# A change to a kernel

A Trainium2 kernel in raw Bass. Each change is traced through the code before it is run; then its result is given, and at the end why.

## The inputs

From the reference program:

~~~python
kernel_name = 'mk_seq_postln_d1_jaxref_r4_a786d5'
_drawn_inputs = setup_inputs
def setup_inputs(seed: int=0):
    np.random.seed(seed)
    _w = jnp.asarray
    def _L0_attn_setup():
        import jax, jax.numpy as jnp
        import numpy as np
        B, N, E, H = (2, 512, 256, 16)
        D = E // H
        LN_EPS = 1e-05
        key = jax.random.key(seed)
        k1, k2 = jax.random.split(key)
        x = jax.random.normal(k1, (B, N, E), dtype=jnp.float32)
        gamma = jnp.ones((E,), dtype=jnp.float32)
        beta = jnp.zeros((E,), dtype=jnp.float32)
        w_qkv = jax.random.normal(k2, (3 * E, E), dtype=jnp.float32) * E ** (-0.5)
        return {'x': x, 'gamma': gamma, 'beta': beta, 'w_qkv': w_qkv}
    _L0_attn_in = _L0_attn_setup()
    def _L0_ffn_setup():
        import jax, jax.numpy as jnp
        import numpy as np
        D_IN, D_HID = (256, 1024)
        def _ternary(key, shape):
            return jax.random.randint(key, shape, -1, 2).astype(jnp.float32)
        def _tlin(x, w, s):
            return jnp.einsum('bsi,oi->bso', x, w) * s
        key = jax.random.key(seed)
        ks = jax.random.split(key, 12)
        inv = lambda fan: 1.0 / np.sqrt(fan).astype(np.float32)
        return {'x': jax.random.normal(ks[0], (4, 512, D_IN), dtype=jnp.float32), 'w1_w': _ternary(ks[1], (D_HID, D_IN)), 'w1_s': jax.random.uniform(ks[2], (D_HID,), dtype=jnp.float32) * inv(D_IN), 'w2_w': _ternary(ks[3], (D_HID, D_IN)), 'w2_s': jax.random.uniform(ks[4], (D_HID,), dtype=jnp.float32) * inv(D_IN), 'h1_w': _ternary(ks[5], (D_HID, D_HID)), 'h1_s': jax.random.uniform(ks[6], (D_HID,), dtype=jnp.float32) * inv(D_HID), 'h2_w': _ternary(ks[7], (D_HID, D_HID)), 'h2_s': jax.random.uniform(ks[8], (D_HID,), dtype=jnp.float32) * inv(D_HID), 'w3_w': _ternary(ks[9], (D_IN, D_HID)), 'w3_s': jax.random.uniform(ks[10], (D_IN,), dtype=jnp.float32) * inv(D_HID)}
    _L0_ffn_in = _L0_ffn_setup()
    _d = {'L0_attn_x': _L0_attn_in['x'], 'L0_attn_gamma': _L0_attn_in['gamma'], 'L0_attn_beta': _L0_attn_in['beta'], 'L0_attn_w_qkv': _L0_attn_in['w_qkv'], 'L0_ffn_w1_w': _L0_ffn_in['w1_w'], 'L0_ffn_w1_s': _L0_ffn_in['w1_s'], 'L0_ffn_w2_w': _L0_ffn_in['w2_w'], 'L0_ffn_w2_s': _L0_ffn_in['w2_s'], 'L0_ffn_h1_w': _L0_ffn_in['h1_w'], 'L0_ffn_h1_s': _L0_ffn_in['h1_s'], 'L0_ffn_h2_w': _L0_ffn_in['h2_w'], 'L0_ffn_h2_s': _L0_ffn_in['h2_s'], 'L0_ffn_w3_w': _L0_ffn_in['w3_w'], 'L0_ffn_w3_s': _L0_ffn_in['w3_s']}
    _x0 = _d['L0_attn_x']
    _d['L0_attn_x'] = jax.random.normal(jax.random.fold_in(jax.random.key(seed), 1), (1, 4096, 256), dtype=_x0.dtype)
    del _x0
    return _d
def setup_inputs(seed=0):
    import zlib
    import numpy as np
    out = dict(_drawn_inputs(seed))
    spreads = {'L0_attn_gamma': (1.0, 0.2), 'L0_attn_beta': (0.0, 0.1)}
    factors = {'L0_ffn_w1_w': 8.0,
     'L0_ffn_w1_s': 8.0,
     'L0_ffn_w2_w': 8.0,
     'L0_ffn_w2_s': 8.0,
     'L0_ffn_h1_w': 8.0,
     'L0_ffn_h1_s': 8.0,
     'L0_ffn_h2_w': 8.0,
     'L0_ffn_h2_s': 8.0,
     'L0_ffn_w3_w': 8.0,
     'L0_ffn_w3_s': 8.0}
    for name, (base, spread) in spreads.items():
        noise = np.random.default_rng([zlib.crc32(name.encode()), seed]).standard_normal(out[name].shape)
        drawn = base * np.exp(spread * noise) if base else spread * noise
        out[name] = jnp.asarray(drawn.astype(out[name].dtype))
    for name, factor in factors.items():
        out[name] = (out[name] * factor).astype(out[name].dtype)
    return out
~~~

## The kernel

This version passes the check below. Parts that the changes do not touch are left out, as marked.

~~~python
import concourse.bass as bass
from concourse import mybir
from contextlib import ExitStack
fp32 = mybir.dt.float32
fp32r = mybir.dt.float32r
bf16 = mybir.dt.bfloat16
int32 = mybir.dt.int32
ALU = mybir.AluOpType
ACT = mybir.ActivationFunctionType
AX = mybir.AxisListType
S, E, H, FF = 4096, 256, 16, 1024
D = E // H
P = 128
EC, FC = E // P, FF // P
QB = 512
NJ = S // QB
TI = QB // P
G, GH = 4, 4
GE = GH * D
LOW_BITS = 12
WC = 2048
EPS = 1e-5
MASK = -1e30
# ... lines 24 to 30 stand in the diff
    return TI * (j + 1)
TBASE = [sum(tiles_of(i) for i in range(j)) for j in range(NJ + 1)]
NT = TBASE[NJ]
def max_unit(j, n):
    h, rest = divmod(n, TI * (j + 1))
    i, c = divmod(rest, j + 1)
    return h, i, c, QB if c < j else P * (i + 1)
# ... lines 38 to 43 stand in the diff
        self.base = {J: sum(units_of(i) for i in maxima if i < J) for J in maxima}
        ahead = [(J, n) for J in maxima for n in range(units_of(J))]
        self.work, at = {}, 0
        for j in steps:
            for t in range(tiles_of(j)):
                self.work[j, t] = ([], [])
        for j in steps:
            T = tiles_of(j)
            goal = min(len(ahead), sum(1 for J, _ in ahead if J <= j + 1) + LEAD[j])
            first = NEXT_MAX_AT if j == NJ - 1 else 0
            begin, stop = at, T - STOP[j]
            for t in range(T):
                upto = begin + (goal - begin) * max(0, min(t + 1, stop) - first) // (stop - first)
                self.work[j, t][0].extend(ahead[at:upto])
                for J, n in ahead[at:upto]:
                    if n == units_of(J) - 1:
                        self.work[j, t][1].append(("max", J))
                if t == ACC_AT and j > 0:
                    self.work[j, t][1].append(("acc", j - 1))
                for J, where in preps.items():
                    if where == (j, t):
# ... lines 65 to 93 stand in the diff
        return self.prep_count(J) if self.steps else 1
    def max_count(self, J):
        return 1 + self.maxima.index(J)
ACC_AT = 1
LEAD = [21, 12, 8, 8, 14, 8, 0, GH * TI * 3]
STOP = [0, 0, 0, 0, 0, 0, 2, 0]
NEXT_MAX_AT = 19
WITHIN = {J: (J - 3, {3: 0, 4: 6, 5: 4, 6: 2, 7: 3}[J]) for J in range(3, NJ)}
START_ORDER = [("qk", NEXT), ("stat", 3), ("qk", NEXT + 1), ("norm", 3), ("qk", NEXT + 2), ("stat", 4), ("norm", 4),
               ("v", NEXT), ("stat", 5), ("norm", 5), ("v", NEXT + 1), ("stat", 6), ("norm", 6), ("v", NEXT + 2),
               ("stat", 7), ("norm", 7), ("max", NEXT), ("max", NEXT + 1)]
STAGED = 3
STAGING = slice(4 * QB, (4 + STAGED) * QB)
STAGED_HEADS = (1, 2)
START = Plan([], {NEXT: None, NEXT + 1: None, NEXT + 2: None}, [NEXT, NEXT + 1])
GROUP = Plan(range(NJ), {**WITHIN, NEXT: (NJ - 1, 4), NEXT + 1: (NJ - 1, 14), NEXT + 2: (NJ - 1, 22)},
             list(range(2, NEXT + 2)))
LAST = Plan(range(NJ), WITHIN, list(range(2, NJ)))
def block_kernel(nc, x, gamma, beta, wqkv, w1, s1, w2, s2, h1w, h1s, h2w, h2s, w3, s3, out):
    with ExitStack() as ctx:
        def sb(name, shape, dt=fp32):
            return ctx.enter_context(nc.sbuf_tensor(name, shape, dt))
# ... lines 116 to 118 left out
        QS = sb("QS", [P, NQ, GH, QB], fp32r)
        early = [QS[:, n, :, :].rearrange("p h q -> p (h q)").rearrange("p (c f) -> p c f", c=w.shape[0] // P)
                 for n, w in enumerate((w1, w2, w3))]
        early_load = [ctx.enter_context(nc.semaphore(f"early_load{n}")) for n in range(3)]
        low_bits = sb("low_bits", [1, 1], int32)
        banks = [ctx.enter_context(nc.psum_tensor(f"bank{i}", [P, 512], fp32)) for i in range(8)]
        with ExitStack() as own:
            def sba(name, shape, dt=fp32):
                return own.enter_context(nc.sbuf_tensor(name, shape, dt))
            xnT = sba("xnT", [P, EC, S])
            KS = sba("KS", [P, GH, S], fp32r)
            V = sba("V", [P, S // P, GH, VW])
            qscale = sba("qscale", [P, 1])
            mask = sba("mask", [P, P], bf16)
            ident16 = sba("ident16", [P, P], bf16)
            PR = sba("PR", [P, NPB, GH, QB])
            norm = Normaliser(nc, own, xres, ident, eps, xnT, PR, banks)
            norm.begin(nc, x, gamma, beta, V, qscale, mask, ident16)
            attend(nc, norm, PR, wqkv, xres, ident, xnT, KS, QS, V, qscale, mask, ident16, banks,
                   (w1, w2, h1w, h2w, w3), low_bits, tuple(zip(early, (w1, w2, w3), early_load)))
        inexact = nc.values_load(low_bits[0:1, 0:1], min_val=0, max_val=2 ** LOW_BITS - 1)
        with nc.If(inexact == 0):
            nc.all_engine_barrier()
            feed_forward_exact(nc, w1, s1, w2, s2, h1w, h1s, h2w, h2s, w3, s3, out, xres, ident, eps, banks,
                               QS, early, early_load)
        with nc.Else():
            nc.all_engine_barrier()
            feed_forward(nc, w1, s1, w2, s2, h1w, h1s, h2w, h2s, w3, s3, out, xres, ident, eps, banks)
def clear(nc, sems):
    for s in sems:
        nc.gpsimd.sem_clear(s)
    nc.all_engine_barrier()
class Normaliser:
    FIRST = 3
    RING = 3
    def __init__(self, nc, ctx, xres, ident, eps, xnT, PR, banks):
        def sem(name):
            return ctx.enter_context(nc.semaphore(name))
        def sb(name, shape, dt=fp32):
            return ctx.enter_context(nc.sbuf_tensor(name, shape, dt))
        self.xres, self.ident, self.eps, self.xnT, self.banks = xres, ident, eps, xnT, banks
        self.xn = PR[:, 0, :, :].rearrange("p h q -> p (h q)").rearrange("p (s i e) -> p s i e", s=2, i=TI)
        self.gb = sb("gb", [P, 2, EC])
        self.stats = sb("stats", [P, TI, 6])
        self.mv = sb("mv", [P, TI, 2])
        self.std = sb("std", [P, TI, 1])
        self.rstd = sb("rstd", [P, TI, 1])
        self.const_load = sem("const_load")
        self.x_load = [sem(f"x_load{c}") for c in range(NJ)]
        self.zeroed = sem("zeroed")
        self.consts = sem("consts")
# ... lines 170 to 175 left out
        self.xnt_ready = sem("xnt_ready")
        self.xnt_done = sem("xnt_done")
# ... lines 178 to 181 left out
        dve.wait_ge(self.stat_done, 2 * TI * c + TI)
        for i in range(TI):
            dve.bn_aggr(self.mv[:, i, :], self.stats[:, i, :]).then_inc(self.stat_done, 1)
    def scale(self, dve, c):
        dve.wait_ge(self.std_done, c + 1)
        dve.reciprocal(self.rstd[:, :, :], self.std[:, :, :]).then_inc(self.rstd_done, 1)
        dve.wait_ge(self.rstd_done, c + 1)
        if c >= 2:
            dve.wait_ge(self.xnt_ready, EC * (c - 1))
        for i in range(TI):
            dve.tensor_scalar(self.xn[:, c % 2, i, :], self.xres[:, TI * c + i, :], self.mv[:, i, 0:1],
                              self.rstd[:, i, :], ALU.subtract, ALU.mult).then_inc(self.xn_done, 1)
    def deviation(self, act, c):
        act.wait_ge(self.stat_done, 2 * TI * (c + 1))
        act.activation(self.std[:, :, :], self.mv[:, :, 1:2], ACT.Sqrt, bias=self.eps[:, :]).then_inc(self.std_done, 1)
    def bank(self, c, f):
        return self.banks[(EC * c + f) % self.RING]
    def transpose(self, pe, c):
        pe.wait_ge(self.xn_done, TI * (c + 1))
        for f in range(EC):
            if EC * c + f >= self.RING:
                pe.wait_ge(self.xnt_done, EC * c + f - self.RING + 1)
            for i in range(TI):
                last = pe.transpose(self.bank(c, f)[:, P * i:P * (i + 1)],
                                    self.xn[:, c % 2, i, P * f:P * (f + 1)], self.ident[:, :])
            last.then_inc(self.xnt_ready, 1)
    def copy(self, act, c):
        for f in range(EC):
            act.wait_ge(self.xnt_ready, EC * c + f + 1)
            act.activation(self.xnT[:, f, QB * c:QB * (c + 1)], self.bank(c, f)[:, :], ACT.Identity,
                           scale=self.gb[:, 0, f:f + 1], bias=self.gb[:, 1, f:f + 1]).then_inc(self.xnt_done, 1)
    def fill(self, pool, KS, QS, stacked, staging, staged_heads):
        pool.memset(QS[ROWS:P, :, :, :].bitcast(fp32), 0.0).then_inc(self.filled, 1)
        parts = [KS[ROWS:P, h:h + 1, :] for h in range(GH) if h not in staged_heads]
        parts += [KS[ROWS:P, h:h + 1, 0:staging.start] for h in staged_heads]
        parts += [KS[ROWS:P, h:h + 1, staging.stop:S] for h in staged_heads]
        for n, part in enumerate(parts):
            pool.wait_ge(self.filled, n + 1)
            pool.memset(part.bitcast(fp32), 1.0).then_inc(self.filled, 1)
        pool.wait_ge(stacked, 16 * 32)
        for n, h in enumerate(staged_heads):
            pool.wait_ge(self.filled, len(parts) + n + 1)
            pool.memset(KS[ROWS:P, h:h + 1, staging].bitcast(fp32), 1.0).then_inc(self.filled, 1)
    def begin(self, nc, x, gamma, beta, V, qscale, mask, ident16):
        ident, eps, zeroed, consts = self.ident, self.eps, self.zeroed, self.consts
        with ExitStack() as ctx:
            block = ctx.enter_context(nc.Block())
            @block.sync
            def _(sp):
                sp.dma_start(self.gb[:, 0, :], gamma).then_inc(self.const_load, 16)
                sp.dma_start(self.gb[:, 1, :], beta).then_inc(self.const_load, 16)
                for c in range(NJ):
                    sp.dma_start(self.xres[:, TI * c:TI * (c + 1), :],
                                 x[0, QB * c:QB * (c + 1), :].rearrange("(t p) e -> p t e", p=P))\
                      .then_inc(self.x_load[c], 16)
            @block.gpsimd
            def _(pool):
                pool.memset(ident[:, :], 0.0).then_inc(zeroed, 1)
                pool.memset(mask[:, :], 0.0).then_inc(zeroed, 1)
# ... lines 241 to 245 left out
                pool.affine_select(out=mask[:, :], in_=mask[:, :], compare_op=ALU.is_ge, fill=MASK, base=0,
# ... lines 247 to 262 left out
            def _(dve):
# ... lines 264 to 267 left out
                dve.tensor_copy(ident16[:, :], ident[:, :]).then_inc(self.cast_done, 1)
# ... lines 269 to 273 left out
def attend(nc, norm, PR, wqkv, xres, ident, xnT, KS, QS, V, qscale, mask, ident16, banks, ff_weights, low_bits, early):
    with ExitStack() as ctx:
        sems = []
        def sem(name):
            sems.append(ctx.enter_context(nc.semaphore(name)))
            return sems[-1]
        def sb(name, shape, dt=fp32):
            return ctx.enter_context(nc.sbuf_tensor(name, shape, dt))
        wg = sb("wg", [P, EC, 3 * GE])
        qk_hi = sb("qk_hi", [P, QB], fp32r)
        qk_lo = sb("qk_lo", [P, QB], fp32r)
        acc_sb = sb("acc_sb", [P, QB])
        pm = sb("pm", [P, GH * TI, NJ])
        rowmax = sb("rowmax", [P, GH * TI])
        mneg = sb("mneg", [P, 2, GH * TI], fp32r)
        mrow = sb("mrow", [2 * GH * TI, P], fp32r)
        recip = sb("recip", [P, TI, GH, 1])
        attn = sb("attn", [P, TI, GH, D])
        low_row = sb("low_row", [1, P])
        low_part = sb("low_part", [P, 1])
# ... lines 294 to 300 stand in the diff
        lo_done = sem("lo_done")
        stacked = sem("stacked")
        v_ready = sem("v_ready")
        v_done = sem("v_done")
        mx_ready = sem("mx_ready")
        mx_done = sem("mx_done")
        rowmax_done = sem("rowmax_done")
        mneg_hi = sem("mneg_hi")
        mneg_done = sem("mneg_done")
        mt_ready = sem("mt_ready")
        mrow_done = sem("mrow_done")
        max_stacked = sem("max_stacked")
        st_ready = sem("st_ready")
        exp_done = sem("exp_done")
        av_done = sem("av_done")
        acc_done = sem("acc_done")
        at_ready = sem("at_ready")
        recip_done = sem("recip_done")
        attn_done = sem("attn_done")
        res_done = sem("res_done")
        first_chunk = sem("first_chunk")
        chunk_load = [sem(f"chunk_load{i}") for i in range(2)]
        or_done = sem("or_done")
# ... lines 324 to 334 stand in the diff
        def hi_part(plan, J):
            return staged(plan, J, STAGED_HEADS[0], qk_hi)
        def lo_part(plan, J):
            return staged(plan, J, STAGED_HEADS[1], qk_lo)
        def ring_bank(plan, *use):
            return RING[plan.bank[use]]
        def tile_count(j, t):
            return TBASE[j] + t + 1
        def weight_chunks():
            for w in ff_weights:
                r = WC // w.shape[1]
                for at in range(0, w.shape[0], P * r):
                    yield w[at:at + P * r, :].rearrange("(p r) f -> p (r f)", r=r).bitcast(int32)
        n_chunks = len(list(weight_chunks()))
        def program(g, plan):
            block = ctx_g.enter_context(nc.Block())
            @block.sync
            def _(sp):
                def load_weights():
                    if NJ - 1 in plan.preps:
                        sp.wait_ge(v_ready, plan.prep_count(NJ - 1))
                    sp.dma_start(wg[:, :, :], wqkv[bass.ds(g + 1, 1), :, :].rearrange("o p (c f) -> p (o c) f", c=EC))\
                      .then_inc(wg_load, 16)
                def stack(j, part, rows_q, rows_k, count=1):
                    for r in rows_q:
                        for h in range(GH):
                            sp.dma_start(QS[r * D:(r + 1) * D, j % NQ:j % NQ + count, h, :].bitcast(fp32),
                                         part[h * D:(h + 1) * D, :].bitcast(fp32)
                                         .rearrange("p (c q) -> p c q", c=count)).then_inc(stacked, 16)
                    for r in rows_k:
                        for h in range(GH):
                            sp.dma_start(KS[r * D:(r + 1) * D, h, QB * j:QB * (j + count)].bitcast(fp32),
                                         part[GE + h * D:GE + (h + 1) * D, :].bitcast(fp32)).then_inc(stacked, 16)
                def stack_block(J):
                    sp.wait_ge(hi_done, plan.prep_count(J))
                    stack(J % NJ, qk_hi, (0, 2), (0, 1))
                    sp.wait_ge(lo_done, plan.prep_count(J))
                    stack(J % NJ, qk_lo, (1, 3), (2, 3))
                def stack_max(J):
                    j = J % NJ
                    sp.wait_ge(mrow_done, plan.max_count(J))
                    for part in range(2):
                        sp.dma_start(QS[MROW + part:MROW + part + 1, j % NQ, :, :].bitcast(fp32),
                                     mrow[part * GH * TI:(part + 1) * GH * TI, :].bitcast(fp32)).then_inc(max_stacked, 16)
                if not plan.steps:
                    load_weights()
                    sp.wait_ge(hi_done, STAGED)
                    stack(0, KS[:, STAGED_HEADS[0], STAGING], (0, 2), (0, 1), STAGED)
                    sp.wait_ge(lo_done, STAGED)
                    stack(0, KS[:, STAGED_HEADS[1], STAGING], (1, 3), (2, 3), STAGED)
                    for J in plan.maxima:
                        stack_max(J)
                for j in plan.steps:
                    for t in range(tiles_of(j)):
                        if (j, t) == (NJ - 3, 0) and NEXT in plan.preps:
                            load_weights()
                        for kind, J in plan.work[j, t][1]:
                            if kind == "qk":
                                stack_block(J)
                            if kind == "max":
                                stack_max(J)
                if plan is LAST:
                    sp.wait_ge(v_ready, plan.prep_count(NJ - 1))
                    for n, chunk in enumerate(weight_chunks()):
# ... lines 399 to 411 left out
            def _(pool):
                if not plan.steps:
                    norm.fill(pool, KS, QS, stacked, STAGING, STAGED_HEADS)
                if plan is LAST:
                    pool.wait_ge(st_ready, st_count(NJ - 1, 0, 0))
# ... lines 417 to 421 left out
            def _(act):
                def high_part(J):
                    count = plan.prep_count(J)
                    act.wait_ge(qk_ready, count)
                    if plan.steps and count > 1:
                        act.wait_ge(stacked, 16 * 32 * (count - 1))
                    act.activation(hi_part(plan, J), ring_bank(plan, "qk", J)[:, :], ACT.Copy, scale=qscale[:, :]).then_inc(hi_done, 1)
                def copy_v(J):
                    j, count = J % NJ, plan.prep_count(J)
                    act.wait_ge(v_ready, count)
                    act.activation(V[:, TI * j:TI * (j + 1), :, 0:D],
                                   ring_bank(plan, "v", J)[:, 0:TI * GE].rearrange("p (i h d) -> p i h d", i=TI, h=GH),
                                   ACT.Copy).then_inc(v_done, 1)
                def copy_max(J):
                    count = plan.max_count(J)
                    act.wait_ge(mt_ready, count)
                    if count > 1:
                        act.wait_ge(max_stacked, 32 * (count - 1))
                    act.activation(mrow[:, :], ring_bank(plan, "max", J)[0:2 * GH * TI, 0:P], ACT.Copy).then_inc(mrow_done, 1)
                def copy_acc(j):
# ... lines 442 to 444 left out
                    act.activation(acc_sb[:, :], ACC[:, :], ACT.Copy).then_inc(acc_done, 1)
                if not plan.steps:
                    for kind, J in START_ORDER:
                        if kind == "stat":
                            norm.deviation(act, J)
                        if kind == "norm":
                            norm.copy(act, J)
                        if kind == "qk":
                            high_part(J)
                        if kind == "v":
                            copy_v(J)
                        if kind == "max":
                            copy_max(J)
                for j in plan.steps:
                    for t in range(tiles_of(j)):
                        off = max(0, P * (t - TI * j))
                        for h in range(GH):
# ... lines 462 to 468 stand in the diff
                        for kind, J in plan.work[j, t][1]:
                            if kind != "acc":
                                {"qk": high_part, "v": copy_v, "max": copy_max}[kind](J)
                if plan.steps:
                    copy_acc(NJ - 1)
            @block.vector
            def _(dve):
                def split(J):
                    count = plan.prep_count(J)
                    dve.wait_ge(hi_done, count)
                    if plan.steps and count > 1:
                        dve.wait_ge(stacked, 16 * 32 * (count - 1))
                    dve.scalar_tensor_tensor(out=lo_part(plan, J), in0=ring_bank(plan, "qk", J)[:, :], scalar=qscale[:, :],
                                             in1=hi_part(plan, J).bitcast(fp32), op0=ALU.mult, op1=ALU.subtract)\
                       .then_inc(lo_done, 1)
                def maximum(J, n):
                    h, i, c, width = max_unit(J % NJ, n)
                    v = plan.base[J] + n
                    dve.wait_ge(mx_ready, v + 1)
                    dve.reduce_max(pm[:, h * TI + i, c:c + 1], ring_bank(plan, "unit", J, n)[:, 0:width], AX.X)\
                       .then_inc(mx_done, 1)
                def row_maximum(J):
                    j, count = J % NJ, plan.max_count(J)
                    dve.wait_ge(mx_done, plan.base[J] + units_of(J))
                    dve.tensor_reduce(rowmax[:, :], pm[:, :, 0:j + 1], axis=AX.X, op=ALU.max).then_inc(rowmax_done, 1)
                    dve.wait_ge(rowmax_done, count)
                    if count > 1:
                        dve.wait_ge(mt_ready, count - 1)
                    dve.tensor_scalar(mneg[:, 0, :], rowmax[:, :], -1.0, None, ALU.mult).then_inc(mneg_hi, 1)
                    dve.wait_ge(mneg_hi, count)
# ... lines 499 to 501 left out
                def attention_out(j):
                    dve.wait_ge(at_ready, j + 1)
                    sums = ring_bank(plan, "acc", j)[:, :].rearrange("p (i h w) -> p i h w", i=TI, h=GH)
                    dve.reciprocal(recip[:, :, :, :], sums[:, :, :, D:D + 1]).then_inc(recip_done, 1)
                    dve.wait_ge(recip_done, j + 1)
                    dve.tensor_tensor(attn[:, :, :, :], sums[:, :, :, 0:D],
                                      recip[:, :, :, :].broadcast_to([P, TI, GH, D]), ALU.mult).then_inc(attn_done, 1)
# ... lines 509 to 528 left out
                if not plan.steps:
                    for kind, J in START_ORDER:
                        if kind == "stat":
                            norm.statistics(dve, J)
                        if kind == "norm":
                            norm.scale(dve, J)
                        if kind == "qk":
                            split(J)
                        if kind == "max":
                            for n in range(units_of(J)):
                                maximum(J, n)
                            row_maximum(J)
                for j in plan.steps:
                    for t in range(tiles_of(j)):
                        units, passes = plan.work[j, t]
                        for J, n in units:
                            maximum(J, n)
                            if n == units_of(J) - 1:
                                row_maximum(J)
                        for kind, J in passes:
                            if kind == "acc":
                                attention_out(J)
                            if kind == "qk":
                                split(J)
                if plan is LAST:
                    test_weights()
                if plan.steps:
                    attention_out(NJ - 1)
# ... lines 557 to 566 stand in the diff
                        pe.wait_ge(lo_done, plan.prep_count(j))
                    if kind == "v":
                        pe.wait_ge(v_done, plan.prep_count(j))
                    if kind == "max":
                        pe.wait_ge(mrow_done, plan.max_count(j))
                    if kind == "acc":
                        pe.wait_ge(attn_done, j + 1)
                def project_qk(J):
                    j = J % NJ
                    if J == NEXT:
                        pe.wait_ge(wg_load, 16)
                    ring_free("qk", J)
                    for c in range(EC):
                        last = pe.matmul(ring_bank(plan, "qk", J)[:, :], wg[:, c, 0:2 * GE], xnT[:, c, QB * j:QB * (j + 1)],
                                         start=(c == 0), stop=(c == EC - 1))
                    last.then_inc(qk_ready, 1)
                def project_v(J):
                    j = J % NJ
                    ring_free("v", J)
                    for i in range(TI):
                        at = QB * j + P * i
                        for c in range(EC):
                            last = pe.matmul(ring_bank(plan, "v", J)[:, GE * i:GE * (i + 1)], xnT[:, c, at:at + P],
                                             wg[:, c, 2 * GE:3 * GE], start=(c == 0), stop=(c == EC - 1))
                    last.then_inc(v_ready, 1)
                def maximum(J, n):
                    j = J % NJ
# ... lines 594 to 597 left out
                    ring_free("unit", J, n)
                    diagonal = c == j
                    bank = ring_bank(plan, "unit", J, n)
                    last = pe.matmul(bank[:, 0:width], QS[0:MROW, j % NQ, h, P * i:P * (i + 1)],
                                     KS[0:MROW, h, QB * c:QB * c + width], start=True, stop=not diagonal)
                    if diagonal:
                        last = pe.matmul(bank[:, width - P:width], ident16[:, :], mask[:, :],
                                         start=False, stop=True)
                    last.then_inc(mx_ready, 1)
                def transpose_max(J):
                    ring_free("max", J)
                    pe.wait_ge(mneg_done, plan.max_count(J))
                    pe.transpose(ring_bank(plan, "max", J)[0:2 * GH * TI, 0:P], mneg[:, :, :].rearrange("p a n -> p (a n)").bitcast(fp32),
                                 ident[:, :]).then_inc(mt_ready, 1)
                def score(j, t, h):
# ... lines 613 to 630 stand in the diff
                    off = max(0, P * (t - TI * j))
                    if t == 0:
                        if j >= 1:
                            pe.wait_ge(acc_done, j)
                        if j in plan.preps:
                            pe.wait_ge(v_done, plan.prep_count(j))
                    pe.wait_ge(exp_done, st_count(j, t, GH - 1))
                    for h in range(GH):
                        last = pe.matmul(ACC[VW * h:VW * (h + 1), off:QB], V[:, t, h, :], PR[:, t % NPB, h, off:QB],
                                         start=(t == 0), stop=(t == tiles_of(j) - 1))
                    last.then_inc(av_done, 1)
                def transpose_acc(j):
                    ring_free("acc", j)
                    pe.wait_ge(acc_done, j + 1)
                    for i in range(TI):
                        last = pe.transpose(ring_bank(plan, "acc", j)[:, P * i:P * (i + 1)], acc_sb[:, P * i:P * (i + 1)], ident[:, :])
                    last.then_inc(at_ready, 1)
                if not plan.steps:
                    for kind, J in START_ORDER:
                        if kind == "norm":
                            norm.transpose(pe, J)
                        if kind == "qk":
                            project_qk(J)
                        if kind == "v":
                            project_v(J)
                        if kind == "max":
                            if J == NEXT:
                                pe.wait_ge(norm.filled, 1 + GH + len(STAGED_HEADS))
                            for n in range(units_of(J)):
                                maximum(J, n)
                            transpose_max(J)
                last_tile = None
                for j in plan.steps:
                    for t in range(tiles_of(j)):
# ... lines 665 to 671 stand in the diff
                        last_tile = j, t
                        for kind, J in passes:
                            {"qk": project_qk, "v": project_v, "max": transpose_max, "acc": transpose_acc}[kind](J)
                if plan.steps:
                    product(*last_tile)
                    transpose_acc(NJ - 1)
        with ExitStack() as ctx_g:
            program(-1, START)
        clear(nc, sems)
        with nc.Fori(0, G - 1) as g:
            with ExitStack() as ctx_g:
                program(g, GROUP)
            clear(nc, sems)
        with ExitStack() as ctx_g:
            program(G - 1, LAST)
def feed_forward_exact(nc, w1, s1, w2, s2, h1w, h1s, h2w, h2s, w3, s3, out, xres, ident, eps, banks,
                       QS, early, early_load):
    with ExitStack() as ctx:
        sems = []
        def sem(name, kept=False):
            s = ctx.enter_context(nc.semaphore("e_" + name))
            if not kept:
                sems.append(s)
            return s
        def sb(name, shape, dt=fp32):
            return ctx.enter_context(nc.sbuf_tensor("e_" + name, shape, dt))
        NB = 4
        NR, NTMP = 6, 4
        RING, TB = banks[0:NR], banks[6:8]
# ... lines 701 to 709 left out
        hid = sb("hid", [P, 2, 2, FC, QB], fp32r)
        tmp = sb("tmp", [P, NTMP, QB])
# ... lines 712 to 744 left out
        def unit(T, n):
            return UNITS * T + n
        def program(b):
            block = ctx_b.enter_context(nc.Block())
            @block.sync
            def _(sp):
                for v, s in enumerate((s1, s2, h1s, h2s)):
# ... lines 752 to 763 left out
            def _(act):
# ... lines 765 to 770 left out
                def copy_x1T(T):
                    for f in range(EC):
                        act.wait_ge(x1t_ready, EC * T + f + 1)
                        act.activation(x1T[:, 0, f, :], TB[f][:, :], ACT.Copy).then_inc(x1t_hi, 1)
                def gated_hi(T, o):
                    act.wait_ge(glu_done, FC * T + o + 1)
                    act.activation(hid[:, T % 2, 0, o, :], tmp[:, unit(T, o) % NTMP, :], ACT.Copy).then_inc(hi_done, 1)
# ... lines 778 to 783 left out
                for T in range(NB):
                    for o in range(FC):
                        act.wait_ge(glu_ready, FC * T + o + 1)
                        tmp_free(unit(T, o))
                        act.activation(tmp[:, unit(T, o) % NTMP, :], RING[2 * (o % 3)][:, :], ACT.Silu,
# ... lines 789 to 792 left out
                    for n in range(2 * FC):
                        u = unit(T, FC + n)
                        act.wait_ge(hid_ready, 2 * FC * T + n + 1)
                        tmp_free(u)
                        act.activation(tmp[:, u % NTMP, :], RING[(4 + n) % NR][:, :], ACT.Gelu,
# ... lines 798 to 807 left out
            def _(dve):
# ... lines 809 to 830 left out
                def x1T_low(T):
                    for f in range(EC):
                        dve.wait_ge(x1t_hi, EC * T + f + 1)
# ... lines 834 to 839 left out
                def y_read(T):
                    if T > 0:
                        dve.wait_ge(stored, 16 * T)
                    for i in range(TI):
                        dve.wait_ge(y_ready, TI * T + i + 1)
                        dve.tensor_tensor(y[:, i, :], RING[2 + i][:, 0:E], s3_sb[:, :], ALU.mult).then_inc(y_done, 1)
# ... lines 846 to 856 left out
                def y_normalise(T):
# ... lines 858 to 860 left out
                    for i in range(TI):
                        last = dve.tensor_scalar(y[:, i, :], y[:, i, :], ymv[:, i, 0:1], yrstd[:, i, :],
                                                 ALU.subtract, ALU.mult)
                    last.then_inc(o_done, 1)
                def y_last():
                    T = NB - 1
                    dve.wait_ge(stored, 16 * T)
                    for i in range(TI):
                        dve.wait_ge(y_ready, TI * T + i + 1)
                        dve.tensor_tensor(y[:, i, :], RING[2 + i][:, 0:E], s3_sb[:, :], ALU.mult).then_inc(y_done, 1)
# ... lines 871 to 881 left out
                for T in range(NB):
                    if T > 0:
                        y_read(T - 1)
                    for o in range(FC):
                        u = unit(T, o)
                        dve.wait_ge(silu_done, FC * T + o + 1)
                        dve.scalar_tensor_tensor(out=tmp[:, u % NTMP, :], in0=RING[2 * (o % 3) + 1][:, :],
# ... lines 889 to 892 left out
                    low_part(unit(T, FC - 1), T % 2, FC - 1)
                    if T > 0:
                        y_statistics(T - 1)
                    for n in range(2 * FC):
                        u = unit(T, FC + n)
# ... lines 898 to 912 left out
            def _(pe):
                def transpose_x1(T):
                    pe.wait_ge(x1_done, TI * (T + 1))
                    for f in range(EC):
                        for i in range(TI):
                            last = pe.transpose(TB[f][:, P * i:P * (i + 1)], y[:, i, P * f:P * (f + 1)], ident[:, :])
                        last.then_inc(x1t_ready, 1)
# ... lines 920 to 922 left out
                for T in range(NB):
                    for o in range(FC):
# ... lines 925 to 928 left out
                        for w, at in ((w1_sb, 0), (w2_sb, 1)):
                            for c in range(EC):
                                if o == 0 and at == 0:
                                    pe.wait_ge(x1t_lo, EC * T + c + 1)
                                for part in range(2):
                                    last = pe.matmul(RING[2 * (o % 3) + at][:, :], w[:, c, P * o:P * (o + 1)],
                                                     x1T[:, part, c, :], start=(c == 0 and part == 0),
                                                     stop=(c == EC - 1 and part == 1))
                        last.then_inc(glu_ready, 1)
                    for n in range(2 * FC):
# ... lines 939 to 946 left out
                        for c in range(FC):
                            if o == 0:
                                pe.wait_ge(parts_done, unit(T, FC * layer) + c + 1)
                            for part in range(2):
                                last = pe.matmul(RING[(4 + n) % NR][:, :], w[:, c, P * o:P * (o + 1)],
                                                 hid[:, (T + layer) % 2, part, c, :], start=(c == 0 and part == 0),
                                                 stop=(c == FC - 1 and part == 1))
                        last.then_inc(hid_ready, 1)
# ... lines 955 to 957 left out
                    order = [(i, c) for c in range(FC) for i in range(TI)]
                    if T == NB - 1:
                        order = sorted(order)
                    for i, c in order:
                        if i == 0:
                            pe.wait_ge(parts_done, unit(T, 2 * FC) + c + 1)
                        for part in range(2):
                            last = pe.matmul(RING[2 + i][:, 0:E], hid[:, T % 2, part, c, P * i:P * (i + 1)],
                                             w3_sb[:, c, :], start=(c == 0 and part == 0),
                                             stop=(c == FC - 1 and part == 1))
                        if c == FC - 1:
                            last.then_inc(y_ready, 1)
        out_v = out.rearrange("o (b t p) e -> b p (o t) e", p=P, t=TI)
        with nc.Fori(0, NJ // NB) as b:
# ... lines 972 to 974 left out
def feed_forward(nc, w1, s1, w2, s2, h1w, h1s, h2w, h2s, w3, s3, out, xres, ident, eps, banks):
    with ExitStack() as ctx:
        sems = []
        def sem(name, kept=False):
            s = ctx.enter_context(nc.semaphore(name))
            if not kept:
                sems.append(s)
            return s
        def sb(name, shape, dt=fp32):
            return ctx.enter_context(nc.sbuf_tensor(name, shape, dt))
        NB = 1
        w1_sb = sb("w1_sb", [P, EC, FF])
        w2_sb = sb("w2_sb", [P, EC, FF])
# ... lines 988 to 993 left out
        x1T = sb("x1T", [P, NB, EC, QB])
        hid = sb("hid", [P, 2, FC, QB])
        gate = sb("gate", [P, 2, QB])
# ... lines 997 to 1006 left out
        NR = 6
        RING, TB = banks[0:NR], banks[6:8]
# ... lines 1009 to 1029 left out
        def program(b):
# ... lines 1031 to 1039 left out
            def _(act):
                def copy_x1T(T):
                    for f in range(EC):
                        act.wait_ge(x1t_ready, EC * T + f + 1)
# ... lines 1044 to 1052 left out
                for T in range(NB):
                    for o in range(FC):
# ... lines 1055 to 1058 left out
                        act.activation(gate[:, n % 2, :], RING[2 * (o % 3)][:, :], ACT.Silu,
# ... lines 1060 to 1064 left out
                    for layer in range(2):
                        for o in range(FC):
                            n = FC * layer + o
                            act.wait_ge(hid_ready, 2 * FC * T + n + 1)
                            act.activation(hid[:, (layer + 1) % 2, o, :], RING[(4 + n) % NR][:, :], ACT.Gelu,
# ... lines 1070 to 1074 left out
            def _(dve):
# ... lines 1076 to 1089 left out
                def gated(T):
                    for o in range(FC):
                        n = FC * T + o
                        dve.wait_ge(silu_done, n + 1)
                        dve.scalar_tensor_tensor(out=hid[:, 0, o, :], in0=RING[2 * (o % 3) + 1][:, :],
                                                 scalar=s_sb[:, 1, o:o + 1], in1=gate[:, n % 2, :],
                                                 op0=ALU.mult, op1=ALU.mult).then_inc(glu_done, 1)
                def residual(T):
                    for i in range(TI):
                        dve.wait_ge(y_ready, TI * T + i + 1)
                        dve.tensor_tensor(y[:, T, i, :], RING[2 + i][:, 0:E], s3_sb[:, :], ALU.mult).then_inc(y_done, 1)
# ... lines 1101 to 1109 left out
                def output(T):
# ... lines 1111 to 1113 left out
                    for i in range(TI):
                        last = dve.tensor_scalar(o_sb[:, T, i, :], y[:, T, i, :], ymv[:, i, 0:1], yrstd[:, i, :],
                                                 ALU.subtract, ALU.mult)
                    last.then_inc(o_done, 1)
# ... lines 1118 to 1127 left out
            def _(pe):
                def transpose_x1(T):
                    pe.wait_ge(x1_done, TI * (T + 1))
                    for f in range(EC):
                        for i in range(TI):
                            last = pe.transpose(TB[f][:, P * i:P * (i + 1)], x1[:, T, i, P * f:P * (f + 1)],
                                                ident[:, :])
                        last.then_inc(x1t_ready, 1)
                transpose_x1(0)
                for T in range(NB):
                    pe.wait_ge(x1t_done, EC * (T + 1))
                    for o in range(FC):
# ... lines 1140 to 1143 left out
                        for w, at in ((w1_sb, 0), (w2_sb, 1)):
                            for c in range(EC):
                                last = pe.matmul(RING[2 * (o % 3) + at][:, :], w[:, c, P * o:P * (o + 1)],
                                                 x1T[:, T, c, :], start=(c == 0), stop=(c == EC - 1))
                        last.then_inc(glu_ready, 1)
                    for layer in range(2):
                        w = (h1_sb, h2_sb)[layer]
                        for o in range(FC):
# ... lines 1152 to 1154 left out
                            for c in range(FC):
# ... lines 1156 to 1159 left out
                                last = pe.matmul(RING[(4 + n) % NR][:, :], w[:, c, P * o:P * (o + 1)],
                                                 hid[:, layer, c, :], start=(c == 0), stop=(c == FC - 1))
                            last.then_inc(hid_ready, 1)
                    if T < NB - 1:
                        transpose_x1(T + 1)
                    for i in range(TI):
                        for c in range(FC):
                            if i == 0:
                                pe.wait_ge(gelu_done, 2 * FC * T + FC + max(c, TI + 1) + 1)
                            last = pe.matmul(RING[2 + i][:, 0:E], hid[:, 0, c, P * i:P * (i + 1)], w3_sb[:, c, :],
                                             start=(c == 0), stop=(c == FC - 1))
                        last.then_inc(y_ready, 1)
        with ExitStack() as ctx_l:
            block = ctx_l.enter_context(nc.Block())
            @block.sync
            def _(sp):
                for v, s in enumerate((s1, s2, h1s, h2s)):
                    sp.dma_start(s_sb[:, v, :], s).then_inc(s_load, 16)
                sp.dma_start(s3_sb[:, :], s3.rearrange("(o e) -> o e", o=1).broadcast_to([P, E])).then_inc(s_load, 16)
                for n, (dst, src) in enumerate(((w1_sb, w1), (w2_sb, w2), (h1_sb, h1w), (h2_sb, h2w), (w3_sb, w3))):
# ... lines 1180 to 1184 left out
        with nc.Fori(0, NJ // NB) as b:
# ... lines 1186 to 1189 left out
def kernel(**inputs):
# ... lines 1191 to 1194 left out
    w = _np.asarray(inputs["L0_attn_w_qkv"]).reshape(3, G, GE, EC, P)
    wqkv = _np.ascontiguousarray(w.transpose(1, 4, 3, 0, 2).reshape(G, P, EC * 3 * GE))
# ... lines 1197 to 1209 left out
    for name, a in laid.items():
        a = _np.ascontiguousarray(a)
        arrays[f"in_{name}_dram"] = a
        args.append(nc.dram_tensor(f"in_{name}_dram", a.shape, _mybir.dt.from_np(a.dtype), kind="ExternalInput").ap())
    for i, (shape, dtype) in enumerate(_OUTS):
        args.append(nc.dram_tensor(f"out_{i}_dram", shape, _mybir.dt.from_np(_np.dtype(dtype)), kind="ExternalOutput").ap())
# ... lines 1216 to 1218 left out
~~~

## The check

Each version is built for the chip and then run in the instruction-level simulator with its race detector on. The run must end, and the outputs must be finite and agree with the reference within bounds. A version can fail by a data race, a semaphore race, a deadlock, NaN or inf, wrong values, a read of memory that it has not written, or a refusal by the build. The simulator fills memory that was never written with NaN and refuses most reads of bytes that still belong to an earlier tile.

## Change 1, to the kernel above

~~~diff
--- before.py
+++ after.py
@@ -24,7 +24,7 @@
 VW = 32
 ROWS = 4 * D
 MROW = P - 2
-NST, NRING, NPB = 3, 4, 2
+NRING, NPB = 7, 2
 AV_AFTER = 2
 NQ = 4
 def tiles_of(j):
@@ -38,6 +38,8 @@
 NEXT = NJ
 def units_of(J):
     return GH * TI * (J % NJ + 1)
+def with_head(units, h):
+    return units[len(units) * h // GH:len(units) * (h + 1) // GH]
 class Plan:
     def __init__(self, steps, preps, maxima):
         self.steps, self.preps, self.maxima = steps, preps, maxima
@@ -65,29 +67,22 @@
                         self.work[j, t][1].append(("qk", J))
                         self.work[j, t + 1][1].append(("v", J))
                 at = upto
-        self.bank, self.former = {}, {}
-        users = [None] * NRING
-        def take(use, ring):
-            bank = ring[len(self.bank) % len(ring)]
-            self.bank[use], self.former[use] = bank, users[bank]
-            users[bank] = use
+        order = []
         if not steps:
             for kind, J in START_ORDER:
                 if kind == "max":
-                    for n in range(units_of(J)):
-                        take(("unit", J, n), range(NRING))
+                    order += [("unit", J, n) for n in range(units_of(J))]
                 if kind in ("qk", "v", "max"):
-                    take((kind, J), range(NRING))
+                    order.append((kind, J))
         for (j, t), (units, passes) in self.work.items():
-            ring = range(NRING) if j < NJ - 1 else range(1, NRING)
-            if (j, t) == (NJ - 1, 0):
-                self.former["scores"] = users[0]
-            for J, n in units:
-                take(("unit", J, n), ring)
-            for use in passes:
-                take(use, ring)
+            for h in range(GH):
+                order.append(("score", j, t, h))
+                order += [("unit", J, n) for J, n in with_head(units, h)]
+            order += passes
         if steps:
-            take(("acc", NJ - 1), range(1, NRING))
+            order.append(("acc", NJ - 1))
+        self.bank = {use: n % NRING for n, use in enumerate(order)}
+        self.former = dict(zip(order, [None] * NRING + order))
     def prep_count(self, J):
         return 1 + list(self.preps).index(J)
     def stack_count(self, J):
@@ -294,7 +289,7 @@
         low_max = sb("low_max", [P, 1], int32)
         chunks = [xnT[:, 0, WC * slot:WC * (slot + 1)].bitcast(int32) for slot in range(2)]
         ored = xnT[:, 1, 0:WC].bitcast(int32)
-        ST, RING, ACC = banks[0:NST], banks[NST:NST + NRING], banks[NST + NRING]
+        RING, ACC = banks[0:NRING], banks[NRING]
         wg_load = sem("wg_load")
         qk_ready = sem("qk_ready")
         hi_done = sem("hi_done")
@@ -324,11 +319,6 @@
         row_load = sem("row_load")
         def st_count(j, t, h):
             return GH * (TBASE[j] + t) + h + 1
-        before_last = GH * TBASE[NJ - 1]
-        ST_LAST = [ST[(before_last + s) % NST] for s in range(NST)] + [RING[0]]
-        def st_bank(j, t, h):
-            n = st_count(j, t, h) - 1
-            return ST_LAST[(n - before_last) % len(ST_LAST)] if j == NJ - 1 else ST[n % NST]
         def staged(plan, J, head, part):
             at = STAGING.start + QB * (J - NEXT)
             return part[:, :] if plan.steps else KS[:, head, at:at + QB]
@@ -462,7 +452,8 @@
                             act.wait_ge(st_ready, st_count(j, t, h))
                             if h == 0 and tile_count(j, t) > NPB:
                                 act.wait_ge(av_done, tile_count(j, t) - NPB)
-                            act.activation(PR[:, t % NPB, h, off:QB], st_bank(j, t, h)[:, off:QB], ACT.Exp)\
+                            act.activation(PR[:, t % NPB, h, off:QB], ring_bank(plan, "score", j, t, h)[:, off:QB],
+                                           ACT.Exp)\
                                .then_inc(exp_done, 1)
                         if t == 0 and j > 0:
                             copy_acc(j - 1)
@@ -557,10 +548,12 @@
             @block.tensor
             def _(pe):
                 def ring_free(*use):
-                    former = plan.former[use] if len(use) > 1 else plan.former[use[0]]
+                    former = plan.former[use]
                     if former is None:
                         return
                     kind, j = former[0:2]
+                    if kind == "score":
+                        pe.wait_ge(exp_done, st_count(*former[1:]))
                     if kind == "unit":
                         pe.wait_ge(mx_done, plan.base[j] + former[2] + 1)
                     if kind == "qk":
@@ -613,18 +606,13 @@
                     off = max(0, P * (t - TI * j))
                     if t == 0 and h == 0 and j in plan.maxima:
                         pe.wait_ge(max_stacked, 32 * plan.max_count(j))
-                    count = st_count(j, t, h)
-                    if count == before_last + NST + 1:
-                        ring_free("scores")
-                    elif count > before_last + NST:
-                        pe.wait_ge(exp_done, count - NST - 1)
-                    elif count > NST:
-                        pe.wait_ge(exp_done, count - NST)
+                    ring_free("score", j, t, h)
+                    bank = ring_bank(plan, "score", j, t, h)
                     diagonal = t >= TI * j
-                    last = pe.matmul(st_bank(j, t, h)[:, off:QB], KS[:, h, P * t:P * (t + 1)],
+                    last = pe.matmul(bank[:, off:QB], KS[:, h, P * t:P * (t + 1)],
                                      QS[:, j % NQ, h, off:QB], start=True, stop=not diagonal)
                     if diagonal:
-                        last = pe.matmul(st_bank(j, t, h)[:, off:off + P], mask[:, :], ident16[:, :],
+                        last = pe.matmul(bank[:, off:off + P], mask[:, :], ident16[:, :],
                                          start=False, stop=True)
                     last.then_inc(st_ready, 1)
                 def product(j, t):
@@ -665,7 +653,7 @@
                         units, passes = plan.work[j, t]
                         for h in range(GH):
                             score(j, t, h)
-                            for J, n in units[len(units) * h // GH:len(units) * (h + 1) // GH]:
+                            for J, n in with_head(units, h):
                                 maximum(J, n)
                             if h == AV_AFTER and last_tile:
                                 product(*last_tile)
~~~

### Trace

1. The diff, hunk by hunk.
 - `NRING, NPB = 7, 2`: the constant `NST` goes, and the ring grows from 4 to 7 banks.
 - `with_head`: names the slice of a tile's units that follows score h.
 - `Plan`: builds a list `order` of scores, units and passes. `bank` is the position modulo 7 and `former` is the use seven positions earlier.
 - `RING, ACC = banks[0:NRING], banks[NRING]`: the ring is now banks 0 to 6 and ACC stays bank 7. It was ST = banks 0 to 2, RING = banks 3 to 6.
 - `before_last`, `ST_LAST` and `st_bank` go.
 - ACT exp reads `ring_bank(plan, "score", j, t, h)`.
 - `ring_free` gains a "score" branch that waits on `exp_done`.
 - `score` calls `ring_free` in place of its three `exp_done` waits, and both of its matmuls write the ring bank.
 - The PE loop uses `with_head`.

2. Does `order` match the PE issue order for the steps? PE does `score(j, t, h)`, then `maximum` over `with_head(units, h)`, for h = 0..3, then the passes, and `transpose_acc(NJ - 1)` last. The builder appends score, units with that head, passes, then `("acc", NJ - 1)`. `product` writes ACC only and takes no ring slot. The two sequences agree. `zip(order, [None] * NRING + order)` gives entry n the entry n-7, which has the same residue modulo 7, hence the same bank. Closed.

3. Are the score waits sound? For the first trip, assume a tile with no units or passes. Entries 0..6 are (0,0,h0..h3) and (0,1,h0..h2), all with former None. Entry 7 is (0,1,h3), former (0,0,h0): `st_count(0,0,0)` = 1, so PE waits `exp_done` >= 1. `st_count(*former[1:])` receives exactly j, t, h. With units in between, the former may be a unit (`mx_done`), qk (`lo_done`), v (`v_done`), max (`mrow_done`) or acc (`attn_done`). Each is the last reader of its bank: split reads qk after waiting on `hi_done`, so `lo_done` also covers the ACT read. Closed for step programs.

4. Can PE wait on something behind itself? exp(j,t,0) waits `av_done` for the tile two before, whose product is issued in the tile before, after h = 2. PE at tile t waits at most for exps of tile t-1 or for earlier uses in the same tile. Those exps need product(t-3), already issued. In the last step, tile (7,0) has nothing special left; `copy_acc(6)` waits for a product issued after its h = 2. ACT's and DVE's passes for tile t need only PE work up to the end of tile t, and PE needs them later, seven entries on. DVE runs all the units of a tile before its passes, and PE has issued all of these before its own passes. No cycle shows.

5. Who else uses banks 0 to 2 while a ring is live? The Normaliser: `return self.banks[(EC * c + f) % self.RING]` with its own `RING = 3`, so banks 0, 1, 2. Chunks 3 to 7 are transposed inside the START program, as the "norm" entries of `START_ORDER`. Formerly START's ring was banks 3 to 6, and no score ran in START, so the two were disjoint. Now START's ring includes banks 0 to 2, and `former` records no Normaliser use.

6. START's ring positions: qk 8 → bank 0, qk 9 → 1, qk 10 → 2, v 8 → 3, v 9 → 4, v 10 → 5, then units of max 8: unit 0 → 6, unit 1 → 0, unit 2 → 1, unit 3 → 2, and so on. Normaliser banks by EC*c+f: c=3: 0,1; c=4: 2,0; c=5: 1,2; c=6: 0,1; c=7: 2,0.

7. Does norm 3 overwrite qk 8 in bank 0 too early? `transpose` waits `xn_done` >= 16, which comes from DVE `scale(3)`. DVE runs split(8), statistics(3), split(9), scale(3), and the Trainium skill says VectorE's queue is strict FIFO; scale also sits behind further waits. split(8) and split(9) read banks 0 and 1 after `hi_done`, so both ACT and DVE reads precede the transposes. Norm 4 into bank 2 waits `xn_done` >= 20, after split(10). Its f=1 into bank 0 waits `xnt_done` >= 7, the copy of index 6. These collisions happen to be ordered.

8. What of v 8, v 9, v 10? They take banks 3, 4, 5, which the Normaliser never touches. That closes.

9. Next the units of max 8 after norm 7. PE's last transposes are index 14 into bank 2 and index 15 into bank 0. They wait `xnt_done` >= 12 and >= 13. ACT then runs `norm.copy(act, 7)`, reading bank 2 and bank 0 and raising `xnt_done` to 15 and 16. Index 13, in bank 1, is copied at 14.
 PE goes straight on to `pe.wait_ge(norm.filled, 1 + GH + len(STAGED_HEADS))`, unit 0 in bank 6, then unit 1 in bank 0.

10. Does `ring_free("unit", 8, 1)` cover the copy? Its former is ("qk", 8), so it waits `lo_done` >= 1, met long before. That says nothing about index 15's copy.

11. Does the `filled` wait cover it indirectly? The Pool's last two memsets follow `stacked` >= 512. The 32 DMAs behind that follow `hi_done` >= 3 and `lo_done` >= 3, i.e. high_part(10) on ACT and split(10) on DVE. On ACT, high_part(10) comes before copies 4 to 7 in `START_ORDER`. So `filled` implies nothing about `xnt_done` 14, 15 or 16. It only makes the copy likely to be done already in time.

12. Does the unit's own chain reach the copy? Unit 0's former is None, and DVE's reduce depends on `mx_ready` only. Four lines of `maximum` (594 to 597) are left out; the passing code had no bank shared with the Normaliser, so nothing printed gives cause for an `xnt_done` wait there. `row_maximum` and `copy_max` come after all 16 units.

13. So unit 1's matmul writes bank 0 with nothing ordering it after ACT's read of that bank in `copy(7)` with f=1. Units 2 and 3 stand the same way to indices 13 and 14 in banks 1 and 2, as far as traced so far. The Trainium skill's PSUM page says a TensorE write and a ScalarE read of one bank and quadrant need a semaphore between them. A bad interleaving would also spoil xnT chunk 7.

14. Weighing: step programs appear sound, and no deadlock is visible. The unordered pair in START is structural and exists on any schedule for a detector that goes by ordering, though values may come out right. The forecast is a data race on PSUM bank 0, 1 or 2 between START's maximum units and the Normaliser's last copies.

Verdict before the run: it fails with a data race (chance of passing: 8 in 100).

### Result

The version failed with a data race.

~~~text
PsumBankConflict: PSUM bank conflict (core 0): Activation READ(bank2) and the earlier PE WRITE(bank2) both use PSUM bank 2, partitions 0-31, and nothing orders them: the earlier instruction is PE instruction #102 and engine Activation is only synchronized with PE instructions through #90.
Prior Instruction I-631 :  PE Matmult out=[dt.float32@bank2_set+384:[[512, 128], [1, 128]]] in=[dt.bfloat16@mask_set:[[128, 128], [1, 128]], dt.bfloat16@ident16_set:[[128, 128], [1, 128]]] start_tensor_calc=False stop_tensor_calc=True tile_size=(128, 128) tile_position=(0, 0)  update:S[mx_ready]++1
Current Instruction I-316 : ACT Activation wait:S[xnt_ready]>=15 out=[dt.float32@xnT_set+3584:[[8192, 128], [1, 512]]] in=[dt.float32@bank2_set:[[512, 128], [1, 512]], dt.float32@gb_set+2:[[4, 128], [1, 1]], dt.float32@gb_set:[[4, 128], [1, 1]], 0] func=ActivationFunctionType.Identity  update:S[xnt_done]++1
~~~

## Trying a fix

Steps 9 to 13 found it. PE #102, updating `mx_ready`, is unit 3's mask matmul (384 = 512 - 128) in bank 2; the Activation waiting on `xnt_ready` >= 15 is `norm.copy(act, 7)` at index 14, writing `xnT` from 3584. PE lacks a wait on that copy.

~~~diff
--- before.py
+++ after.py
@@ -645,4 +645,5 @@
                             if J == NEXT:
                                 pe.wait_ge(norm.filled, 1 + GH + len(STAGED_HEADS))
+                                pe.wait_ge(norm.xnt_done, EC * NJ)
                             for n in range(units_of(J)):
                                 maximum(J, n)
~~~

`EC * NJ` is 16, the count after index 15 is copied, so banks 0, 1 and 2 are all free of Normaliser reads before any maximum unit. The copies need only transposes that PE has issued earlier, and ACT reaches them before `copy_max`, so no deadlock appears. The seven-bank ring of the step programs has not yet been reached by the run; its `former` waits look complete, which leaves a small risk of a second fault. Chance of passing: 91 in 100.

The patched version passed the check.

The run confirms that the wait orders the units after the Normaliser's copies, and that the seven-bank ring passes in the step programs too; the patched version was not run on a chip. The patch cures the fault and keeps the change. Unit 0, in bank 6, gives up its overlap with the copies in banks 0 and 2; placed before unit 1, the same wait would spare it.

## Why change 1 failed

The deciding rule, in the Trainium skill's PSUM page, is that two engines on one bank and quadrant need an order between them. `former` lists plan uses only. Before the change `RING` was banks 3 to 6, and banks 0 to 2 held scores, which START never issues. A chip could be harmed, depending on timing: a collision, or a maximum unit's output copied into chunk 7 of xnT.

The trace in hindsight. Step 5 found the shared banks, and steps 9, 10, 12 and 13 decided it.

Step 1 miscounts in "its three `exp_done` waits": the old `score` had two `exp_done` waits and one `ring_free("scores")`. Nothing in the verdict rests on it.

Step 11 is false in "likely to be done already in time": the message lists the PE write as the earlier access, ahead of the copy. Its ground is false too: PE waits for `filled` >= 1 + 4 + 2 = 7, which the first memset and the six `parts` reach before Pool's `stacked` wait. The last two memsets (8 and 9) and the 32 DMAs are not behind that wait.

Step 12 rested on left-out lines in `maximum`; the first result shows that they do not order unit 3 against the copy. The pair on bank 0 was not reported.

To carry over. When separate PSUM bank sets are merged into one ring, list every other user of those banks in each program that draws from the ring, and check that some order, by the ring's reuse wait or another chain of waits, separates that user's accesses from the ring's, in whichever direction the bank changes hands.
